# A change to a kernel

A Trainium2 kernel in raw Bass. Each change is traced through the code before it is run; then its result is given, and at the end why.

## The inputs

From the reference program:

~~~python
kernel_name = 'mk_adaln_d2_jaxref_r8_ba14d4'
~~~

The reference program's inputs, by name, type and shape:

~~~text
L0_attn_x: float32 [32, 256, 128]
L0_attn_Wq: float32 [128, 128]
L0_attn_Wk: float32 [128, 128]
L0_attn_Wv: float32 [128, 128]
L0_attn_Wo: float32 [128, 128]
L0_attn_ln_g: float32 [128]
L0_attn_ln_b: float32 [128]
L0_attn_head_scales: float32 [8]
L0_attn_head_dirs: float32 [8, 3]
L0_ffn_gate_w: bfloat16 [32, 128]
L0_ffn_bias: float32 [32]
L0_ffn_W1: bfloat16 [32, 128, 64]
L0_ffn_W3: bfloat16 [32, 128, 64]
L0_ffn_W2: bfloat16 [32, 64, 128]
L0_ffn_sw1: bfloat16 [64, 128]
L0_ffn_sw3: bfloat16 [64, 128]
L0_ffn_sw2: bfloat16 [128, 64]
L0_c: float32 [32, 128]
L0_wmod: float32 [128, 768]
L1_attn_Wk: float32 [128, 128]
L1_attn_bk: float32 [128]
L1_attn_Wq: float32 [128, 128]
L1_attn_bq: float32 [128]
L1_attn_Wv: float32 [128, 128]
L1_attn_bv: float32 [128]
L1_attn_Wbeta: float32 [16, 128]
L1_attn_bbeta: float32 [16]
L1_attn_conv_k: float32 [128, 4]
L1_attn_conv_q: float32 [128, 4]
L1_attn_conv_v: float32 [128, 4]
L1_attn_rms_w: float32 [8]
L1_attn_Wout: float32 [128, 128]
L1_attn_bout: float32 [128]
L1_ffn_norm_scale: float32 [128]
L1_ffn_w_router: float32 [8, 128]
L1_ffn_w_up: float32 [8, 704, 128]
L1_ffn_w_down: float32 [8, 128, 352]
L1_c: float32 [32, 128]
L1_wmod: float32 [128, 768]
~~~

## The kernel

This version passes the check below. Parts that the changes do not touch are left out, as marked.

~~~python
from contextlib import ExitStack
import numpy as np
import concourse.bass as bass
from concourse import mybir
F32 = mybir.dt.float32
BF16 = mybir.dt.bfloat16
U32 = mybir.dt.uint32
ALU = mybir.AluOpType
ACT = mybir.ActivationFunctionType
AX = mybir.AxisListType
B, T, D = 32, 256, 128
N = B * T
LN_EPS = 1e-5
RMS_EPS = 1e-6
CH = 512
# ... lines 16 to 26 left out
E1, HID, K1 = 8, 352, 2
# ... lines 28 to 160 left out
RC = CH // SLOT
class Rstd:
    STEPS = 7
# ... lines 164 to 182 left out
def load_phase(nc, dram, g):
    SIDE = PAR * TILES
    LAST = NCH // PAR - 1
    ROOT = Rstd.STEPS
    with Scope(nc, "load") as s:
        rows = s.sb("rows", [128, 4, PAR, TILES, D])
        unit = s.sb("unit", [128, PAR, TILES, D])
# ... lines 190 to 197 left out
        shift = s.sb("shift", [128, 2, 2 * SIDE])
# ... lines 199 to 202 left out
        c = s.sems("ln_in stats moments v guess newton shift")
        k = [s.sems("rows_in0 rows_in1 rows_in2 rows_in3 unit by_channel modulated by_token unit2 by_channel2 xn x_turned passed", par) for par in range(PAR)]
# ... lines 205 to 207 left out
        both = range(PAR)
# ... lines 209 to 212 left out
        def _(sp):
            for i in range(0, LAST + 1):
                for par in both:
                    if i > 3:
                        sp.wait_ge(k[par].unit, i - 3)
# ... lines 218 to 223 left out
        def _(pe):
# ... lines 225 to 232 left out
            def channels(i):
                for par in both:
                    pe.wait_ge(k[par].unit, i + 1)
# ... lines 236 to 269 left out
        def _(act):
            def modulate(i):
                for par in both:
# ... lines 273 to 276 left out
                    for j in range(BPC):
                        b = batch(i, par, j)
                        last = nc.scalar.activation(h[:, i % 3, par, j * T:(j + 1) * T], channel[par][:, j * T:(j + 1) * T],
                                                    ACT.Identity, scale=g.mod[:, 0, 1, bass.ds(b, 1)],
                                                    bias=g.mod[:, 0, 0, bass.ds(b, 1)])
                    last.then_inc(k[par].modulated, 1)
            def norm2(i):
                run = i + 1
                act.wait_ge(c.shift, run + 1)
                for par in both:
# ... lines 287 to 289 left out
                    for r in range(TILES):
                        j = SIDE + par * TILES + r
                        last = nc.scalar.activation(unit2[:, par, r, :], token[par][:, 128 * r:128 * r + 128], ACT.Identity,
                                                    scale=y[:, run % 2, j:j + 1], bias=shift[:, run % 2, j:j + 1])
                    last.then_inc(k[par].unit2, 1)
            def affine(i):
                for par in both:
                    act.wait_ge(k[par].by_channel2, i + 1)
                    nc.scalar.activation(g.xnT[:, cols(i, par)], channel2[par][:, :], ACT.Identity,
                                         scale=ln[:, 0:1], bias=ln[:, 1:2]).then_inc(k[par].xn, 1)
# ... lines 300 to 308 left out
        def _(dve):
# ... lines 310 to 321 left out
            def roots(run, first, done):
                some = slice(first, 2 * SIDE)
                dve.wait_ge(c.stats, done)
                if run > 0:
                    dve.wait_ge(c.shift, run)
                for j in range(first, 2 * SIDE):
                    last = nc.vector.bn_aggr(moments[:, j, :], stats[:, j, :])
                last.then_inc(c.moments, 1)
                dve.wait_ge(c.moments, run + 1)
                nc.vector.tensor_scalar(v[:, some], moments[:, some, 1], LN_EPS, None, ALU.add).then_inc(c.v, 1)
                dve.wait_ge(c.v, run + 1)
                if run > 1:
                    for par in both:
                        dve.wait_ge(k[par].unit, min(run + 1, LAST + 1))
                        dve.wait_ge(k[par].unit2, run - 1)
                root = y[:, run % 2, some]
                nc.vector.tensor_scalar(root.bitcast(mybir.dt.int32), v[:, some].bitcast(mybir.dt.int32),
                                        -0.5, Rstd.MAGIC, ALU.mult, ALU.add).then_inc(c.guess, 1)
                dve.wait_ge(c.guess, run + 1)
                refine_roots(nc, dve, root, t[:, some], v[:, some], c.newton, ROOT * run)
                dve.wait_ge(c.newton, ROOT * (run + 1))
                nc.vector.scalar_tensor_tensor(shift[:, run % 2, some], moments[:, some, 0], -1.0, root, ALU.mult, ALU.mult)\
                    .then_inc(c.shift, 1)
# ... lines 345 to 365 left out
        def _(pool):
            def norm(i, run, first):
                pool.wait_ge(c.shift, run + 1)
                for par in both:
# ... lines 370 to 376 left out
                    last.then_inc(k[par].unit, 1)
# ... lines 378 to 386 left out
def attention_phase(nc, dram, g):
    with Scope(nc, "attn") as s:
# ... lines 389 to 421 left out
        k = s.sems("w_in cleared ones share_ready q_made k_made v_made rows_made kp_made tq tk q_ready k_ready v_turned"
                   " rows_copied less_qp kp_copied ran_max ran_min ga_made gb_made less_max geo_cols geo_own"
                   " recip coef weighted combined summed out_made x_done")
        by_bank = [s.sems("scored max_read att_exp", n) for n in range(BANKS)]
# ... lines 426 to 429 left out
        def _(sp):
            sp.dma_start(w[:, :, :], dram["w_attn"]).then_inc(k.w_in, 16)
            sp.dma_start(wo[:, :], dram["wo"]).then_inc(k.w_in, 16)
            sp.dma_start(dirs[:, :, :], dram["dirs"]).then_inc(k.w_in, 16)
            sp.dma_start(hs[:, :], dram["hs"]).then_inc(k.w_in, 16)
        @block.tensor
        def _(pe):
            pe.wait_ge(k.w_in, 64)
# ... lines 438 to 464 left out
            def scores(b, par, gr):
                pe.wait_ge(by_group[gr].q_diag, b + 1)
                pe.wait_ge(k.k_ready, b + 1)
                for bank in range(BANKS):
# ... lines 469 to 479 left out
                    last.then_inc(by_bank[bank].scored, 1)
# ... lines 481 to 513 left out
        def _(act):
            act.wait_ge(k.cleared, 2)
            def geo_exps(b, par, gr):
# ... lines 517 to 519 left out
                for n in range(1, KB):
                    nc.scalar.activation(p_geo[:, gr, EARLY_OFF[n]:EARLY_OFF[n + 1]],
                                         kp_wide[:, par, gr, 0:n, :].rearrange("p n i -> p (n i)"), ACT.Exp,
                                         scale=geo_cols[:, par, 0, n, gr:gr + 1], bias=geo_cols[:, par, 1, n, gr:gr + 1])
# ... lines 524 to 535 left out
            def front(b, par):
# ... lines 537 to 542 left out
                nc.scalar.activation(less_qp[:, :], q_rows_ps[:, 0:T], ACT.Copy, scale=-1.0).then_inc(k.less_qp, 1)
# ... lines 544 to 558 left out
        def _(dve):
# ... lines 560 to 564 left out
            dve.wait_ge(k.w_in, 64)
# ... lines 566 to 599 left out
            def read_max(b, gr):
                for bank in range(BANKS):
                    dve.wait_ge(by_bank[bank].scored, GROUPS * b + gr + 1)
# ... lines 603 to 629 left out
            def coefs(b):
# ... lines 631 to 635 left out
                nc.vector.tensor_tensor(grouped, grouped, share[:, :, :].rearrange("p g s -> p (g s)")[:, :, None]
                                        .to_broadcast([128, 2 * GROUPS, KB]), ALU.mult).then_inc(k.coef, 1)
# ... lines 638 to 677 left out
        def _(pool):
# ... lines 679 to 681 left out
            def combine(b):
                pool.wait_ge(k.coef, b + 1)
                nc.gpsimd.tensor_tensor(ow[:, :, :, :].rearrange("p g n d -> p (g n) d"),
                                        oT[:, :, :, 0:DH0].rearrange("p g n d -> p (g n) d"),
                                        coef[:, :, :].rearrange("p g n -> p (g n)")[:, :, None]
                                        .to_broadcast([128, 2 * GROUPS * KB, DH0]), ALU.mult).then_inc(k.weighted, 1)
# ... lines 688 to 692 left out
            def add_turned(b, par):
# ... lines 694 to 699 left out
                if b > 1:
                    for bank in range(BANKS):
                        pool.wait_ge(by_bank[bank].scored, GROUPS * (b - 1))
# ... lines 703 to 709 left out
            def spread_queries(b, par):
                pool.wait_ge(k.q_ready, b + 1)
                for gr in range(GROUPS):
                    if b > 0:
                        for bank in range(BANKS):
                            pool.wait_ge(by_bank[bank].scored, GROUPS * (b - 1) + gr + 1)
# ... lines 716 to 752 left out
    def __call__(self, ins, wait=True):
# ... lines 754 to 762 left out
def route_phase(nc, dram, g):
    SIDE = PAR * TILES
    CHOICES = SIDE * K0
    LAST = NCH // PAR - 1
# ... lines 767 to 769 left out
    with Scope(nc, "route") as s:
        gate_w = s.sb("gate_w", [128, E0], BF16)
        gate_wf = s.sb("gate_wf", [128, E0])
        bias = s.sb("bias", [128, E0])
        iota = s.sb("iota", [128, CAP], BF16)
        before = s.sb("before", [128, 128], BF16)
# ... lines 776 to 779 left out
        unit = s.sb("unit", [128, PAR * CH])
        turned_var = s.sb("turned_var", [128, PAR * RC, SLOT])
        root_v = s.sb("root_v", [128, PAR * RC])
        root_y = s.sb("root_y", [128, PAR * RC])
# ... lines 784 to 805 left out
        mid = s.ps("mid", (128, PAR * CH))
        var = s.ps("var", (128, PAR * CH))
        logits, counts, slots_ps = s.ps("logits"), s.ps("counts"), s.ps("slots_ps")
        c = s.sems("w_in zeroed consts cleared zero_out centered squared var var_turned v guess newton inv unit modulated"
# ... lines 810 to 813 left out
        STEPS = 2 * SIDE + 11
        MASKED = 2 * SIDE + 5
        ROOT = Rstd.STEPS
# ... lines 817 to 822 left out
        def _(sp):
            sp.dma_start(gate_w[:, :], dram["gate_w"]).then_inc(c.w_in, 16)
            sp.dma_start(bias[:, :], dram["gate_bias"].to_broadcast([128, E0])).then_inc(c.w_in, 16)
# ... lines 826 to 831 left out
            for i in range(0, LAST + 1):
                sp.wait_ge(c.rows_read, i + 1)
# ... lines 834 to 840 left out
        def _(pe):
            pe.wait_ge(c.consts, 5)
            nc.tensor.matmul(slots_ps[:, 0:3 * E0], zero_bf[:, :], zero_bf[:, 0:3 * E0], start=True, stop=False)
            def center(i):
                pe.wait_ge(c.unit, i)
# ... lines 846 to 848 left out
            def variance(i):
                pe.wait_ge(c.squared, i + 1)
                pe.wait_ge(c.rows_read, i)
# ... lines 852 to 901 left out
        def _(act):
            def squares(i):
                act.wait_ge(c.centered, i + 1)
                act.wait_ge(c.var, i)
                nc.scalar.activation(sq[:, :], mid[:, :], ACT.Square).then_inc(c.squared, 1)
            def modulate(i):
                act.wait_ge(c.unit, i + 1)
                for j in range(PAR * BPC):
                    b = i * (PAR * BPC) + j
                    last = nc.scalar.activation(g.xnT[:, bass.ds(b * T, T)], unit[:, j * T:(j + 1) * T], ACT.Identity,
                                                scale=g.mod[:, 0, 4, bass.ds(b, 1)], bias=g.mod[:, 0, 3, bass.ds(b, 1)])
# ... lines 913 to 919 left out
            def copy_rows(i):
# ... lines 921 to 923 left out
                nc.scalar.activation(rows[:, i % 2, :, 0:D], var[:, :].rearrange("p (j c) -> p j c", c=D), ACT.Copy).then_inc(c.rows_read, 1)
# ... lines 925 to 969 left out
        def _(dve):
# ... lines 971 to 974 left out
            nc.vector.tensor_copy(before[:, :], g.t("before")).then_inc(c.consts, 1)
            nc.vector.tensor_copy(ones[:, :], g.t("ones")).then_inc(c.consts, 1)
            nc.vector.tensor_copy(iota[:, :], g.t("iota")[:, 0:CAP]).then_inc(c.cleared, 1)
            dve.wait_ge(c.w_in, 32)
            nc.vector.tensor_copy(gate_wf[:, :], gate_w[:, :]).then_inc(c.consts, 1)
            dve.wait_ge(c.cleared, 2)
            def norm(i):
# ... lines 982 to 992 left out
                dve.wait_ge(c.newton, ROOT * (i + 1))
                if i > 0:
                    dve.wait_ge(c.unit, i)
                nc.vector.transpose(inv[:, :].rearrange("p (n i) -> p n i", i=SLOT),
                                    root_y[:, :, None].to_broadcast([128, PAR * RC, SLOT])).then_inc(c.inv, 1)
# ... lines 998 to 1000 left out
                nc.vector.tensor_tensor(unit[:, :], mid[:, :], inv[:, :], ALU.mult).then_inc(c.unit, 1)
# ... lines 1002 to 1035 left out
            def rank(i):
                dve.wait_ge(c.mask, i + 1)
                nc.vector.tensor_tensor(place[:, :, :], counts[:, 0:SIDE * E0].rearrange("p (j e) -> p j e", e=E0),
                                        base[:, None, :].to_broadcast([128, SIDE, E0]), ALU.add).then_inc(c.placed, 1)
# ... lines 1040 to 1073 left out
def experts_phase(nc, dram, g):
    LAST = E0 // PAR - 1
    AHEAD = 8
    with Scope(nc, "exp") as s:
# ... lines 1078 to 1096 left out
        c = s.sems("w_in sw_ready w13 w2 turned x_copied up gate hid down y up_s gate_s hid_s shared x_done added0 added1")
# ... lines 1098 to 1101 left out
        def _(sp):
            sp.dma_start(sw_bf[:, :, :], dram["sw13"]).then_inc(c.w_in, 16)
            sp.dma_start(sw2_bf[:, :], dram["sw2"]).then_inc(c.w_in, 16)
            sp.dma_start(w13_bf[:, :, :], dram["w13"]).then_inc(c.w_in, 16)
            sp.dma_start(w2_bf[:, :, :], dram["w2"]).then_inc(c.w_in, 16)
# ... lines 1107 to 1173 left out
        def _(act):
            def copy_x(i):
                act.wait_ge(c.turned, i + 1)
                act.wait_ge(c.up, i)
                nc.scalar.activation(xgT[:, :, :].rearrange("p n t -> p (n t)"), turned[:, 0:PAR * 128], ACT.Copy).then_inc(c.x_copied, 1)
# ... lines 1179 to 1187 left out
            act.wait_ge(c.w_in, 64)
            nc.scalar.activation(sw2[:, :], sw2_bf[:, :], ACT.Copy).then_inc(c.sw_ready, 1)
            nc.scalar.activation(w2[:, :, :], w2_bf[:, :, :], ACT.Copy).then_inc(c.w2, 1)
# ... lines 1191 to 1198 left out
        def _(dve):
            dve.wait_ge(c.w_in, 64)
# ... lines 1201 to 1233 left out
def project_phase(nc, dram, g):
    LEAD = CONV - 1
    HEADS = H1
    SUMS = PAR * TILES * HEADS
    ROOT = Rstd.STEPS
    SIDE = PAR * TILES
    RING = 4
    with Scope(nc, "proj") as s:
# ... lines 1242 to 1244 left out
        bias = s.sb("bias", [128, 4])
# ... lines 1246 to 1251 left out
        root_y = s.sb("root_y", [128, SIDE + 2 * SUMS])
        root_t = s.sb("root_t", [128, SIDE + 2 * SUMS])
        shift = s.sb("shift", [128, PAR * TILES])
        unit = s.sb("unit", [128, PAR, TILES, D])
# ... lines 1256 to 1266 left out
        sums = s.ps("sums", (128, 512))
        wide = s.ps("wide")
        c = s.sems("w_in wide zeroed picks stats moments norm_v own guess newton shift length inv_made narrow narrow_out"
                   " tapped tap_added")
        k = [s.sems("rows_in summed turned x_added x_out by_token unit by_channel modulated made0 made1 made2 made3"
# ... lines 1272 to 1274 left out
        LAST = NCH // PAR - 1
        cols = lambda i, par: bass.ds(i * (PAR * CH) + par * CH, CH)
        both = range(PAR)
# ... lines 1278 to 1281 left out
        def _(sp):
            for dst, name in ((w[:, :, :], "w1_qkv"), (wb[:, :], "w_beta"), (bias[:, :], "b1"), (taps[:, :, :], "taps")):
                sp.dma_start(dst, dram[name]).then_inc(c.w_in, 16)
# ... lines 1285 to 1297 left out
        def _(pe):
# ... lines 1299 to 1314 left out
            def channels(i):
                for par in both:
                    pe.wait_ge(k[par].unit, i + 1)
# ... lines 1318 to 1344 left out
            def sum_squares(i, n):
                if n == 0 and i > 0:
                    pe.wait_ge(c.own, i)
                for par in both:
                    pe.wait_ge((k[par].sq0, k[par].sq1)[n], i + 1)
                    for r in range(TILES):
                        first = n * SUMS + par * TILES + r
                        last = nc.tensor.matmul(sums[:, first:first + SUMS - PAR * TILES + 1:PAR * TILES], sq[:, par, 128 * r:128 * r + 128],
# ... lines 1353 to 1409 left out
        def _(act):
            act.wait_ge(c.wide, 2)
            act.wait_ge(c.zeroed, 1)
            def norm(i):
                act.wait_ge(c.shift, i + 1)
                for par in both:
# ... lines 1416 to 1418 left out
                    for r in range(TILES):
                        j = par * TILES + r
                        last = nc.scalar.activation(unit[:, par, r, :], front[par][:, 128 * r:128 * r + 128], ACT.Identity,
                                                    scale=root_y[:, j:j + 1], bias=shift[:, j:j + 1])
                    last.then_inc(k[par].unit, 1)
            def modulate(i):
                for par in both:
# ... lines 1426 to 1428 left out
                    for j in range(BPC):
                        b = i * (PAR * BPC) + par * BPC + j
                        last = nc.scalar.activation(h3[:, par, j * T:(j + 1) * T], front[par][:, j * T:(j + 1) * T],
                                                    ACT.Identity, scale=g.mod[:, 1, 1, bass.ds(b, 1)],
                                                    bias=g.mod[:, 1, 0, bass.ds(b, 1)])
                    last.then_inc(k[par].modulated, 1)
            def pads(i, n):
                for par in both:
# ... lines 1437 to 1444 left out
                    nc.scalar.activation(pad[:, par, n, :, LEAD:LEAD + T], result[:, :].rearrange("p (b t) -> p b t", t=T),
                                         ACT.Identity, bias=bias[:, n:n + 1])
                    nc.scalar.activation(kept[n][:, cols(i, par)], result[:, :], ACT.Identity, scale=taps[:, n, LEAD:CONV],
                                         bias=last_bias[:, n:n + 1])\
# ... lines 1449 to 1458 left out
            def rates(i):
                for par in both:
# ... lines 1461 to 1464 left out
                    nc.scalar.activation(rate[:, i % 2, par, :], made[2 + par][:, :], ACT.Sigmoid, bias=bias[:, 3:4])\
# ... lines 1466 to 1472 left out
            def narrow(i):
# ... lines 1474 to 1477 left out
                nc.scalar.activation(inv_t[:, :, :].rearrange("p n t -> p (n t)"), wide[:, 0:256], ACT.Copy).then_inc(c.narrow_out, 1)
            def tap_values(i):
                for tap in range(LEAD):
                    for par in both:
# ... lines 1482 to 1485 left out
                        nc.scalar.activation(tapped[:, use % RING], pad[:, par, 2, :, tap:tap + T], ACT.Copy,
                                             scale=taps[:, 2, tap:tap + 1]).then_inc(c.tapped, 1)
# ... lines 1488 to 1508 left out
        def _(dve):
            nc.vector.memset(pad[:, :, :, :, 0:LEAD], 0.0).then_inc(c.zeroed, 1)
            dve.wait_ge(c.w_in, 64)
            nc.vector.tensor_copy(wb_wide[:, :, :], wb[:, :, None].to_broadcast([128, H1, DH1])).then_inc(c.wide, 1)
            nc.vector.tensor_tensor(last_bias[:, :], bias[:, 0:3], taps[:, :, LEAD], ALU.mult).then_inc(c.wide, 1)
# ... lines 1514 to 1522 left out
            def statistics(i):
# ... lines 1524 to 1529 left out
                if i > 0:
                    for par in both:
                        dve.wait_ge(k[par].unit, i)
# ... lines 1533 to 1535 left out
            def roots(run, norm, lengths):
                some = slice(0 if norm is not None else SIDE, SIDE + 2 * SUMS if lengths is not None else SIDE)
                if norm is not None:
                    dve.wait_ge(c.moments, norm + 1)
                    nc.vector.tensor_scalar(root_v[:, 0:SIDE], moments[:, :, 1], LN_EPS, None, ALU.add).then_inc(c.norm_v, 1)
                    dve.wait_ge(c.norm_v, norm + 1)
                if lengths is not None:
                    for par in both:
                        dve.wait_ge(k[par].sums0, lengths + 1)
                        dve.wait_ge(k[par].sums1, lengths + 1)
                    if lengths > 0:
                        dve.wait_ge(c.length, 3 * lengths)
                    nc.vector.tensor_scalar(root_v[:, SIDE:], sums[:, 0:2 * SUMS], 1e-30, None, ALU.max).then_inc(c.own, 1)
                    dve.wait_ge(c.own, lengths + 1)
                nc.vector.tensor_scalar(root_y[:, some].bitcast(mybir.dt.int32), root_v[:, some].bitcast(mybir.dt.int32),
                                        -0.5, Rstd.MAGIC, ALU.mult, ALU.add).then_inc(c.guess, 1)
                dve.wait_ge(c.guess, run + 1)
                refine_roots(nc, dve, root_y[:, some], root_t[:, some], root_v[:, some], c.newton, ROOT * run)
                dve.wait_ge(c.newton, ROOT * (run + 1))
                if norm is not None:
                    nc.vector.scalar_tensor_tensor(shift[:, :], moments[:, :, 0], -1.0, root_y[:, 0:SIDE], ALU.mult, ALU.mult)\
                        .then_inc(c.shift, 1)
# ... lines 1558 to 1568 left out
            def invert(i):
# ... lines 1570 to 1572 left out
                nc.vector.tensor_tensor(flat, root_v[:, SIDE:], root_y[:, SIDE:], ALU.mult).then_inc(c.length, 1)
# ... lines 1574 to 1579 left out
                nc.vector.tensor_tensor(queries, queries, g.t("inv_weight_t")[:, None, :]
                                        .to_broadcast([128, HEADS * PAR * BPC, T // 128]), ALU.mult).then_inc(c.inv_made, 1)
            def scale(i, n, par):
# ... lines 1583 to 1585 left out
            def scales(i):
                scale(i, 0, 0)
                scale(i, 0, 1)
                scale(i, 1, 1)
                scale(i, 1, 0)
            add_experts(0)
            statistics(0)
            roots(0, 0, None)
            for i in range(0, LAST + 1):
# ... lines 1595 to 1599 left out
                roots(i + 1, i + 1 if i < LAST else None, i - 1 if i > 0 else None)
# ... lines 1601 to 1605 left out
            roots(LAST + 2, None, LAST)
# ... lines 1607 to 1655 left out
def delta_phase(nc, dram, g):
# ... lines 1657 to 1661 left out
    QUAD = 4
# ... lines 1663 to 1668 left out
    with Scope(nc, "delta") as s:
        W = s.sb("W", [128, RING, DH1, B])
        sW = s.sb("sW", [128, RING, COLS])
        A = s.sb("A", [128, 8, COLS])
# ... lines 1673 to 1753 left out
        def _(act):
            def rates(i, group):
# ... lines 1756 to 1759 left out
                nc.scalar.activation(b_ps[group % 2][:, 0:GT * B].rearrange("p (t b) -> p t b", b=B),
                                     by_token(g.bT, first, GT), ACT.Copy).then_inc(k.b_in, 1)
            def own_values(group, d):
# ... lines 1763 to 1765 left out
                ins = nc.scalar.activation(v_own[:, group % AHEAD, d], by_token(g.vT, GT * group, GT), ACT.Copy,
                                           scale=g.t("less_own")[:, d:d + 1])
                if d == DH1 - 1:
                    ins.then_inc(k.v_in, 1)
            def scale(step):
# ... lines 1771 to 1773 left out
                nc.scalar.activation(sW[:, step % RING, :], W[:, step % RING].rearrange("p d b -> p (d b)"), ACT.Copy,
                                     scale=g.t("step")[:, bass.ds(step, 1)]).then_inc(k.scaled, 1)
            def evacuate(quad, parity):
                act.wait_ge(k.out_made, quad + 1)
                nc.scalar.activation(by_token(g.vT, QUAD * quad, QUAD),
                                     out_ps[parity][:, 0:QUAD * B].rearrange("p (t b) -> p t b", b=B), ACT.Copy)\
# ... lines 1780 to 1787 left out
            def body(i):
                for pp in range(8):
# ... lines 1790 to 1796 left out
                    if pair > 0:
                        scale(2 * pair - 2)
                        scale(2 * pair - 1)
# ... lines 1800 to 1802 left out
            scale(T - 2)
            scale(T - 1)
# ... lines 1805 to 1807 left out
        def _(dve):
# ... lines 1809 to 1822 left out
            def product(i, pp, h):
# ... lines 1824 to 1828 left out
                state = W[:, (2 * pp - 1) % RING, :, some(h)][:, None, :, :].to_broadcast([128, 2, DH1, HALF])
                rate = b_ps[pp // 4][:, 2 * (pp % 4) * B:(2 * (pp % 4) + 2) * B].rearrange("p (t b) -> p t b", b=B)
                nc.vector.tensor_tensor(m1[:, h], state, rate[:, :, None, some(h)].to_broadcast([128, 2, DH1, HALF]),
                                        ALU.mult).then_inc(by_half[h].m1, 1)
            def change(i, pp, h):
                pair = 8 * i + pp
                dve.wait_ge(by_half[h].u, pair + 1)
                key = by_token(g.kT, 2 * pair, 2)[:, :, None, some(h)].to_broadcast([128, 2, DH1, HALF])
# ... lines 1837 to 1869 left out
        def _(pool):
# ... lines 1871 to 1877 left out
            def body(i):
                for t in range(BODY):
# ... lines 1880 to 1886 left out
                    if t % QUAD == QUAD - 1:
# ... lines 1888 to 1892 left out
                        sums = A[:, first:first + QUAD].rearrange("p t (d b) -> p t d b", d=DH1)
                        query = by_token(g.qT, step - (QUAD - 1), QUAD)[:, :, None, :].to_broadcast([128, QUAD, DH1, B])
                        nc.gpsimd.tensor_tensor(m3[:, t // QUAD % 2], sums, query, ALU.mult).then_inc(k.m3, 1)
            bodies(pool, body)
def mix_phase(nc, dram, g):
    I32 = mybir.dt.int32
    HEADS = H1
    SIDE = PAR * TILES
    ROOT = Rstd.STEPS
    RMS, NORM, HEAD = slice(0, SIDE), slice(SIDE, 2 * SIDE), slice(2 * SIDE, 2 * SIDE + SIDE * HEADS)
# ... lines 1903 to 1905 left out
    LAST = NCH // PAR - 1
    PIECES = 4
    with Scope(nc, "mix") as s:
# ... lines 1909 to 1915 left out
        root_y = s.sb("root_y", [128, 2, HEAD.stop])
        root_t = s.sb("root_t", [128, HEAD.stop])
        shift = s.sb("shift", [128, 2, SIDE])
# ... lines 1919 to 1921 left out
        mixed = s.sb("mixed", [128, PAR, CH])
        unit = s.sb("unit", [128, PAR, TILES, D])
# ... lines 1924 to 1937 left out
        before = s.sb("before", [128, 128], BF16)
# ... lines 1939 to 1952 left out
        place_of = s.sb("place_of", [128, SIDE, K1])
        base = s.sb("base", [128, E1])
        mid = [s.ps(f"mid{par}") for par in range(PAR)]
        front = [s.ps(f"front{par}") for par in range(PAR)]
# ... lines 1957 to 1963 stand in the diff
                   " logits scored route mask placed counted owned ranked exp named slots")
        k = [s.sems("sq0 wide on out_made mixed x_added by_token unit by_channel modulated sq2 turned rows_read skipped",
                    par) for par in range(PAR)]
        sent = list(s.sems("sent_even sent_odd").values())
        block = s.block()
        cols = lambda i, par: bass.ds(i * (PAR * CH) + par * CH, CH)
        both = range(PAR)
        @block.sync
        def _(sp):
            for dst, name in ((w_out[:, :], "w1_out"), (router[:, :], "router"), (per_channel[:, :], "cols1")):
                sp.dma_start(dst, dram[name]).then_inc(c.w_in, 16)
# ... lines 1975 to 1988 left out
        @block.tensor
        def _(pe):
            pe.wait_ge(c.w_ready, 2)
            pe.wait_ge(c.consts, 5)
# ... lines 1993 to 2000 stand in the diff
                        first = par * TILES + r
                        last = nc.tensor.matmul(head_sums[:, first:first + 128 - SIDE + 1:SIDE], sq[:, 0, par, 128 * r:128 * r + 128],
                                                g.t("same_head")[:, 0:128:DH1], start=True, stop=True)
                last.then_inc(c.heads, 1)
            def narrow(i):
# ... lines 2006 to 2011 stand in the diff
                for par in both:
                    if i > 0:
                        pe.wait_ge(k[par].mixed, i)
                    for r in range(TILES):
                        last = nc.tensor.matmul(mid[par][:, 128 * r:128 * r + 128], pick[:, par * TILES + r, :], inv_t[:, :],
                                                start=True, stop=True)
                    last.then_inc(k[par].wide, 1)
            def project_out(i, par):
                pe.wait_ge(k[par].on, i + 1)
                nc.tensor.matmul(mid[par][:, :], w_out[:, :], on[:, par, :], start=True, stop=True).then_inc(k[par].out_made, 1)
# ... lines 2022 to 2030 left out
            def channels(i, par):
                pe.wait_ge(k[par].unit, i + 1)
                for r in range(TILES):
                    last = nc.tensor.transpose(front[par][:, 128 * r:128 * r + 128], unit[:, par, r, :], g.t("ident"))
                last.then_inc(k[par].by_channel, 1)
            def router_and_rows(i):
                if i > 0:
                    pe.wait_ge(c.counted, i)
                for par in both:
                    pe.wait_ge(k[par].modulated, i + 1)
                    if i > 0:
                        pe.wait_ge(k[par].rows_read, i)
# ... lines 2043 to 2048 left out
            def sum_rows(i):
                if i > 0:
                    pe.wait_ge(c.sums_read, i)
                for par in both:
                    pe.wait_ge(k[par].sq2, i + 1)
                    for r in range(TILES):
                        j = par * TILES + r
                        last = nc.tensor.matmul(row_sums[:, j:j + 1], sq[:, 1, par, 128 * r:128 * r + 128],
                                                g.t("ones")[:, 0:1], start=True, stop=True)
                last.then_inc(c.row_sums, 1)
            def count(i):
# ... lines 2060 to 2063 left out
                flat = mask[:, :, :].rearrange("p j e -> p (j e)")
                WIDTH = (SIDE + 1) * E1
                nc.tensor.matmul(counts, before[:, :], flat, start=True, stop=False)
                for d in range(1, SIDE + 1):
                    last = nc.tensor.matmul(counts[:, d * E1:WIDTH], ones[:, :], flat[:, 0:WIDTH - d * E1],
# ... lines 2069 to 2089 stand in the diff
                    back(b + 1)
                if 0 <= b <= LAST:
                    sum_rows(b)
# ... lines 2093 to 2099 stand in the diff
                for par in both:
                    nc.scalar.activation(sq[:, 0, par, :], g.vT[:, cols(i, par)], ACT.Square).then_inc(k[par].sq0, 1)
            def narrow(i):
                act.wait_ge(c.narrow, i + 1)
                if i > 0:
                    for par in both:
                        act.wait_ge(k[par].wide, i)
                nc.scalar.activation(inv_t[:, :], narrow_ps, ACT.Copy).then_inc(c.narrow_out, 1)
            def norm(i):
                act.wait_ge(c.shift, i + 1)
                for par in both:
                    act.wait_ge(k[par].by_token, i + 1)
                    if i > 0:
                        act.wait_ge(k[par].by_channel, i)
# ... lines 2114 to 2121 stand in the diff
                if i > 0:
                    act.wait_ge(k[par].x_added, i)
                nc.scalar.activation(mixed[:, par, :], mid[par][:, :], ACT.Identity, bias=per_channel[:, 1:2])\
                    .then_inc(k[par].mixed, 1)
            def modulate(i, par):
# ... lines 2127 to 2130 left out
                for j in range(BPC):
                    b = i * (PAR * BPC) + par * BPC + j
                    last = nc.scalar.activation(h4[:, par, j * T:(j + 1) * T], front[par][:, j * T:(j + 1) * T],
                                                ACT.Identity, scale=g.mod[:, 1, 4, bass.ds(b, 1)],
                                                bias=g.mod[:, 1, 3, bass.ds(b, 1)])
                last.then_inc(k[par].modulated, 1)
            def square(i):
                if i > 0:
                    act.wait_ge(c.row_sums, i)
                for par in both:
                    act.wait_ge(k[par].modulated, i + 1)
# ... lines 2142 to 2148 stand in the diff
                        act.wait_ge(done, 16 * SIDE * K1 // 2 * (i - 1))
                for r in range(TILES):
# ... lines 2151 to 2157 stand in the diff
                nc.scalar.activation(ex[:, :, :], less[:, :, :], ACT.Exp).then_inc(c.exp, 1)
            def scale_up(n):
                if n == 0:
                    act.wait_ge(c.up_in, 16)
                some = g.w_up[:, n * (2 * E1 // PIECES):(n + 1) * (2 * E1 // PIECES), :]
# ... lines 2163 to 2168 stand in the diff
                if 0 <= b <= LAST:
                    norm(b)
                if b >= 1:
                    copy_rows(b - 1, 0)
                for par in both:
# ... lines 2174 to 2176 left out
                        modulate(b, par)
                if 0 <= b <= LAST:
                    square(b)
                if b >= 1:
                    copy_rows(b - 1, 1)
# ... lines 2182 to 2189 stand in the diff
            nc.vector.tensor_scalar(w_out[:, :], w_out[:, :], per_channel[:, 0:1], None, ALU.mult).then_inc(c.w_ready, 1)
            nc.vector.tensor_scalar(router[:, :], router[:, :], per_channel[:, 2:3], None, ALU.mult).then_inc(c.w_ready, 1)
            nc.vector.tensor_copy(before[:, :], g.t("before")).then_inc(c.consts, 1)
            nc.vector.tensor_copy(ones[:, :], g.t("ones")).then_inc(c.consts, 1)
# ... lines 2194 to 2198 left out
            def roots(run, heads, norm, rms):
                some = slice(RMS.start if rms is not None else NORM.start if norm is not None else HEAD.start,
                             HEAD.stop if heads is not None else NORM.stop if norm is not None else RMS.stop)
                now = run % 2
                if run > 0:
                    dve.wait_ge(c.newton, ROOT * run)
                if rms is not None:
                    dve.wait_ge(c.row_sums, rms + 1)
                    nc.vector.tensor_scalar(root_v[:, RMS], row_sums, 1.0 / D, RMS_EPS, ALU.mult, ALU.add).then_inc(c.sums_read, 1)
                    dve.wait_ge(c.sums_read, rms + 1)
                if norm is not None:
                    dve.wait_ge(c.moments, norm + 1)
                    nc.vector.tensor_scalar(root_v[:, NORM], moments[:, :, 1], LN_EPS, None, ALU.add).then_inc(c.norm_v, 1)
                    dve.wait_ge(c.norm_v, norm + 1)
                if heads is not None:
                    dve.wait_ge(c.heads, heads + 1)
                    nc.vector.tensor_scalar(root_v[:, HEAD], head_sums, 1.0 / DH1, RMS_EPS, ALU.mult, ALU.add)\
                        .then_inc(c.heads_read, 1)
                    dve.wait_ge(c.heads_read, heads + 1)
# ... lines 2218 to 2227 stand in the diff
                dve.wait_ge(c.guess, run + 1)
                refine_roots(nc, dve, y, root_t[:, some], root_v[:, some], c.newton, ROOT * run)
                dve.wait_ge(c.newton, ROOT * (run + 1))
                if norm is not None:
                    nc.vector.scalar_tensor_tensor(shift[:, now, :], moments[:, :, 0], -1.0, root_y[:, now, NORM], ALU.mult, ALU.mult)\
                        .then_inc(c.shift, 1)
            def scale_heads(i):
                for par in both:
                    dve.wait_ge(k[par].wide, i + 1)
                    if i > 0:
                        dve.wait_ge(k[par].out_made, i)
                    nc.vector.tensor_tensor(on[:, par, :], mid[par][:, :], g.vT[:, cols(i, par)], ALU.mult).then_inc(k[par].on, 1)
            def add_mixed(i):
                dve.wait_ge(c.x_first if i == 0 else c.x_rest, 16)
                for par in both:
                    dve.wait_ge(k[par].mixed, i + 1)
                    for j in range(BPC):
                        b = i * (PAR * BPC) + par * BPC + j
                        x = g.keptT[:, bass.ds(b * T, T)]
                        last = nc.vector.scalar_tensor_tensor(x, mixed[:, par, j * T:(j + 1) * T],
                                                              g.mod[:, 1, 2, bass.ds(b, 1)], x, ALU.mult, ALU.add)
                    last.then_inc(k[par].x_added, 1)
# ... lines 2250 to 2267 left out
                                                              g.mod[:, 1, 5, bass.ds(b, 1)], x, ALU.mult, ALU.add)
                    last.then_inc(k[par].skipped, 1)
            def choose(i):
                then = Chain(dve, c.route, ROUTE, i)
# ... lines 2272 to 2278 stand in the diff
                    then(nc.vector.tensor_tensor(tied[:, :, :], scores[:, :, :], best[:, :, n:n + 1].to_broadcast([128, SIDE, E1]),
                                                 ALU.is_equal))
                    then(nc.vector.tensor_tensor(tied[:, :, :], tied[:, :, :], from_end[:, None, :].to_broadcast([128, SIDE, E1]),
                                                 ALU.mult))
                    if n == 0:
                        if i > 0:
                            dve.wait_ge(c.exp, i)
                        then(nc.vector.tensor_tensor(less[:, :, 0:E1], scores[:, :, :], best[:, :, 0:1].to_broadcast([128, SIDE, E1]),
                                                     ALU.subtract), wait=False)
                    then(nc.vector.tensor_reduce(first[:, :], tied[:, :, :], AX.X, ALU.max))
                    then(nc.vector.tensor_tensor(onehot[:, :, n, :], tied[:, :, :], first[:, :, None].to_broadcast([128, SIDE, E1]),
# ... lines 2290 to 2293 left out
                then(nc.vector.tensor_tensor(less[:, :, E1:E1 + K1], best[:, :, :], best[:, :, 0:1].to_broadcast([128, SIDE, K1]),
# ... lines 2295 to 2297 left out
                with nc.allow_low_precision(reason="sums of one-hot rows are 0 or 1"):
                    then(nc.vector.tensor_tensor(mask[:, 0:SIDE, :], onehot[:, :, 0, :], onehot[:, :, 1, :], ALU.add), wait=False)
                return then
            def rank(i):
# ... lines 2302 to 2304 left out
                nc.vector.tensor_tensor(place[:, :, :], counts[:, 0:SIDE * E1].rearrange("p (j e) -> p j e", e=E1),
                                        base[:, None, :].to_broadcast([128, SIDE, E1]), ALU.add).then_inc(c.placed, 1)
                dve.wait_ge(c.placed, i + 1)
                nc.vector.tensor_tensor(base[:, :], base[:, :], counts[:, SIDE * E1:(SIDE + 1) * E1], ALU.add).then_inc(c.counted, 1)
                nc.vector.tensor_tensor(own[:, :, :, :], onehot[:, :, :, :], place[:, :, None, :].to_broadcast([128, SIDE, K1, E1]),
# ... lines 2310 to 2314 left out
            def share(i, then):
# ... lines 2316 to 2318 left out
                then(nc.vector.tensor_tensor(g.gate1[:, tiles(i), :], ex[:, :, E1:E1 + K1], total[:, :, None].to_broadcast([128, SIDE, K1]),
                                             ALU.mult))
            def tile_table():
# ... lines 2322 to 2330 left out
                table(nc.vector.tensor_tensor(past[:, :, :], g.t("iota")[:, :, None].to_broadcast([128, TILES1, E1]),
                                              ends[:, None, :].to_broadcast([128, TILES1, E1]), ALU.is_ge))
                table(nc.vector.tensor_reduce(of_tile[:, :], past[:, :, :], AX.X, ALU.add))
                table(nc.vector.tensor_scalar(g.tile_expert[:, :], of_tile[:, :], E1 - 1.0, None, ALU.min), wait=False)
# ... lines 2335 to 2351 stand in the diff
                    statistics(b + 1)
                if 0 <= b <= LAST:
                    skip(b)
        @block.gpsimd
        def _(pool):
# ... lines 2357 to 2369 left out
            def send(i):
# ... lines 2371 to 2381 left out
                for par in both:
                    pool.wait_ge(k[par].rows_read, i + 1)
# ... lines 2384 to 2395 left out
def ffn_phase(nc, dram, g):
# ... lines 2397 to 2401 left out
    with Scope(nc, "ffn") as s:
# ... lines 2403 to 2470 left out
        def _(act):
            def copy_x(n):
# ... lines 2473 to 2476 left out
                nc.scalar.activation(xgT[:, n % 4, :], x_ps[par][:, 0:128], ACT.Copy).then_inc(k[par].x_copied, 1)
            def bring_gate(n):
# ... lines 2479 to 2481 left out
                nc.scalar.activation(w_up[:, n % 4, 1, 0:HID], g.w_up[:, bass.ds(e * 2 + 1, 1), :].rearrange("c o h -> c (o h)"),
                                     ACT.Copy).then_inc(k[n % 2].w_gate, 1)
# ... lines 2484 to 2529 left out
def combine_phase(nc, dram, g, out):
    with Scope(nc, "comb") as s:
        rows = s.sb("rows", [128, PAR, K1, TILES, D])
        part = s.sb("part", [128, PAR, K1, TILES, D])
        mixed = s.sb("mixed", [128, PAR, TILES, D])
# ... lines 2535 to 2538 left out
        k = [s.sems("in0 in1 part0 part1 mixed turned y back copied out", par) for par in range(PAR)]
# ... lines 2540 to 2542 left out
        both = range(PAR)
# ... lines 2544 to 2553 left out
        def _(pe):
            for i in range(0, NCH // PAR):
                for par in both:
                    pe.wait_ge(k[par].mixed, i + 1)
                    pe.wait_ge(k[par].y, i)
                    for r in range(TILES):
                        last = nc.tensor.transpose(by_channel[par][:, 128 * r:128 * r + 128], mixed[:, par, r, :], g.t("ident"))
# ... lines 2561 to 2569 left out
        def _(act):
            for i in range(0, NCH // PAR):
                for par in both:
                    act.wait_ge(k[par].back, i + 1)
                    act.wait_ge(k[par].out, 16 * i)
                    nc.scalar.activation(done[:, par].rearrange("p r c -> p (r c)"), by_row[par][:, :], ACT.Copy)\
# ... lines 2576 to 2582 left out
        def _(dve):
            for i in range(0, NCH // PAR):
                for c in range(K1):
                    for par in both:
                        dve.wait_ge((k[par].in0, k[par].in1)[c], 16 * (i + 1))
                        share = g.gate1[:, bass.ds(i * (PAR * TILES) + par * TILES, TILES), c:c + 1]
                        nc.vector.tensor_tensor(part[:, par, c], rows[:, par, c], share.to_broadcast([128, TILES, D]), ALU.mult)\
                            .then_inc((k[par].part0, k[par].part1)[c], 1)
                for par in both:
# ... lines 2592 to 2594 left out
                    nc.vector.tensor_tensor(mixed[:, par], part[:, par, 0], part[:, par, 1], ALU.add).then_inc(k[par].mixed, 1)
# ... lines 2596 to 2648 left out
def build(nc, dram, out):
# ... lines 2650 to 2652 left out
    with ExitStack() as ctx:
# ... lines 2654 to 2661 left out
        g.mod = ctx.enter_context(nc.sbuf_tensor("mod", [128, 2, 6, B], F32))
# ... lines 2663 to 2702 left out
~~~

## The check

Each version is built for the chip and then run in the instruction-level simulator with its race detector on. The run must end, and the outputs must be finite and agree with the reference within bounds. A version can fail by a data race, a semaphore race, a deadlock, NaN or inf, wrong values, a read of memory that it has not written, or a refusal by the build. The simulator fills memory that was never written with NaN and refuses most reads of bytes that still belong to an earlier tile.

## Change 1, to the kernel above

~~~diff
--- before.py
+++ after.py
@@ -1957,7 +1957,7 @@
         rowt = [s.ps(f"rowt{par}") for par in range(PAR)]
         small = s.ps("small")
         sums = s.ps("sums")
-        head_sums, narrow_ps, row_sums = sums[:, 0:128], sums[:, 128:256], sums[:, 256:256 + SIDE]
+        head_sums, narrow_ps, row_sums = sums[:, 0:128], mid[0][:, 0:128], sums[:, 256:256 + SIDE]
         logits, counts = small[:, 0:SIDE * E1], small[:, SIDE * E1:(2 * SIDE + 1) * E1]
         c = s.sems("w_in w_ready x_first x_rest up_in up_scaled down_in consts picks region filled spare_in fills_in table ids_made"
                    " heads heads_read row_sums sums_read norm_v guess newton shift stats moments narrow narrow_out"
@@ -1993,8 +1993,8 @@
             def sum_heads(i):
                 if i > 0:
                     pe.wait_ge(c.heads_read, i)
-                if i > 2:
-                    pe.wait_ge(c.sums_read, i - 2)
+                if i > 3:
+                    pe.wait_ge(c.sums_read, i - 3)
                 for par in both:
                     pe.wait_ge(k[par].sq0, i + 1)
                     for r in range(TILES):
@@ -2006,6 +2006,7 @@
                 pe.wait_ge(c.newton, ROOT * (i + 1))
                 if i > 0:
                     pe.wait_ge(c.narrow_out, i)
+                    pe.wait_ge(k[0].mixed, i)
                 nc.tensor.transpose(narrow_ps, root_y[:, i % 2, HEAD], g.t("ident")).then_inc(c.narrow, 1)
             def widen(i):
                 pe.wait_ge(c.narrow_out, i + 1)
@@ -2069,21 +2070,20 @@
                                             start=False, stop=d == SIDE)
                 last.then_inc(c.mask, 1)
             sum_heads(0)
+            sum_heads(1)
             for b in range(-1, LAST + 2):
                 if b + 1 <= LAST:
                     if b == -1:
                         pe.wait_ge(c.picks, SIDE)
                     narrow(b + 1)
                     widen(b + 1)
-                if b == -1:
-                    sum_heads(1)
                 for par in both:
                     if b + 1 <= LAST:
                         project_out(b + 1, par)
                     if 0 <= b <= LAST:
                         channels(b, par)
-                if b >= 0 and b + 2 <= LAST:
-                    sum_heads(b + 2)
+                if b + 3 <= LAST:
+                    sum_heads(b + 3)
                 if b >= 1:
                     count(b - 1)
                 if b + 1 <= LAST:
@@ -2093,7 +2093,6 @@
                     router_and_rows(b)
         @block.scalar
         def _(act):
-            act.wait_ge(c.w_in, 48)
             def head_squares(i):
                 if i > 0:
                     act.wait_ge(c.heads, i)
@@ -2114,8 +2113,8 @@
                     for r in range(TILES):
                         j = par * TILES + r
                         last = nc.scalar.activation(unit[:, par, r, :], front[par][:, 128 * r:128 * r + 128], ACT.Identity,
-                                                    scale=root_y[:, (i + 1) % 2, SIDE + j:SIDE + j + 1],
-                                                    bias=shift[:, (i + 1) % 2, j:j + 1])
+                                                    scale=root_y[:, i % 2, SIDE + j:SIDE + j + 1],
+                                                    bias=shift[:, i % 2, j:j + 1])
                     last.then_inc(k[par].unit, 1)
             def add_bias(i, par):
                 act.wait_ge(k[par].out_made, i + 1)
@@ -2142,7 +2141,7 @@
                     nc.scalar.activation(sq[:, 1, par, :], h4[:, par, :], ACT.Square).then_inc(k[par].sq2, 1)
             def copy_rows(i, par):
                 if par == 0:
-                    act.wait_ge(c.newton, ROOT * (i + 3))
+                    act.wait_ge(c.newton, ROOT * (i + 4))
                 act.wait_ge(k[par].turned, i + 1)
                 if i > 1:
                     for done in sent:
@@ -2151,7 +2150,7 @@
                     j = par * TILES + r
                     last = nc.scalar.activation(rows[:, i % 2, par, r, :, 0:D],
                                                 rowt[par][:, None, 128 * r:128 * r + 128].to_broadcast([128, K1, D]),
-                                                ACT.Copy, scale=root_y[:, i % 2, j:j + 1])
+                                                ACT.Copy, scale=root_y[:, (i + 1) % 2, j:j + 1])
                 last.then_inc(k[par].rows_read, 1)
             def exps(i):
                 act.wait_ge(c.route, ROUTE * i + MASKED)
@@ -2163,6 +2162,8 @@
                 nc.scalar.activation(some, some, ACT.Copy, scale=per_channel[:, 2:3]).then_inc(c.up_scaled, 1)
             head_squares(0)
             head_squares(1)
+            head_squares(2)
+            act.wait_ge(c.w_in, 48)
             for b in range(-1, LAST + 2):
                 if b + 1 <= LAST:
                     narrow(b + 1)
@@ -2182,8 +2183,8 @@
                     exps(b - 1)
                 if 0 <= b < PIECES:
                     scale_up(b)
-                if b + 3 <= LAST:
-                    head_squares(b + 3)
+                if b + 4 <= LAST:
+                    head_squares(b + 4)
         @block.vector
         def _(dve):
             dve.wait_ge(c.w_in, 48)
@@ -2218,10 +2219,10 @@
                 if run > 1:
                     dve.wait_ge(c.narrow, min(run - 1, LAST + 1))
                     for par in both:
-                        if run > 2:
-                            dve.wait_ge(k[par].unit, min(run - 2, LAST + 1))
                         if run > 3:
-                            dve.wait_ge(k[par].rows_read, run - 3)
+                            dve.wait_ge(k[par].unit, min(run - 3, LAST + 1))
+                        if run > 4:
+                            dve.wait_ge(k[par].rows_read, run - 4)
                 y = root_y[:, now, some]
                 nc.vector.tensor_scalar(y.bitcast(I32), root_v[:, some].bitcast(I32), -0.5, Rstd.MAGIC, ALU.mult, ALU.add)\
                     .then_inc(c.guess, 1)
@@ -2272,7 +2273,7 @@
                 for par in both:
                     dve.wait_ge(k[par].turned, i + 1)
                 nc.vector.tensor_tensor(score[:, :, :], logits.rearrange("p (j e) -> p j e", e=E1),
-                                        root_y[:, i % 2, RMS][:, :, None].to_broadcast([128, SIDE, E1]), ALU.mult).then_inc(c.scored, 1)
+                                        root_y[:, (i + 1) % 2, RMS][:, :, None].to_broadcast([128, SIDE, E1]), ALU.mult).then_inc(c.scored, 1)
                 dve.wait_ge(c.scored, i + 1)
                 def first_best(scores, n):
                     then(nc.vector.tensor_reduce(best[:, :, n], scores[:, :, :], AX.X, ALU.max))
@@ -2335,17 +2336,23 @@
                 table(nc.vector.tensor_tensor(past[:, :, :], past[:, :, :], jump[:, None, :].to_broadcast([128, TILES1, E1]), ALU.mult))
                 table(nc.vector.tensor_reduce(first_row[:, :], past[:, :, :], AX.X, ALU.add))
                 table(nc.vector.scalar_tensor_tensor(g.tile_row[:, :], g.t("iota"), 128.0, first_row[:, :], ALU.mult, ALU.add))
+            def round_of_roots(b):
+                roots(b + 2, b + 2 if b + 2 <= LAST else None, b if 0 <= b <= LAST else None, b - 1 if b >= 1 else None)
+            round_of_roots(-2)
             for b in range(-1, LAST + 2):
-                roots(b + 1, b + 1 if b + 1 <= LAST else None, b if 0 <= b <= LAST else None, b - 1 if b >= 1 else None)
+                if b >= 0:
+                    round_of_roots(b)
+                if b + 1 <= LAST:
+                    scale_heads(b + 1)
+                if b == -1:
+                    round_of_roots(b)
                 then = choose(b - 1) if b >= 1 else None
                 if b + 1 <= LAST:
-                    scale_heads(b + 1)
+                    add_mixed(b + 1)
                 if b >= 1:
                     rank(b - 1)
                 if b == LAST + 1:
                     tile_table()
-                if b + 1 <= LAST:
-                    add_mixed(b + 1)
                 if b >= 1:
                     share(b - 1, then)
                 if b + 1 <= LAST:
~~~

### Trace

1. Hunks in order.
   - `narrow_ps` moves from bank `sums` to `mid[0][:, 0:128]`.
   - PE `sum_heads` waits `sums_read` i-3 instead of i-2.
   - PE `narrow` gains `k[0].mixed` >= i.
   - PE order: `sum_heads(0)` and `(1)` come first, then `sum_heads(b + 3)` in the loop.
   - ACT: the `w_in` wait moves below three `head_squares`; the loop does `head_squares(b + 4)`.
   - Parities: `norm` takes i%2; `copy_rows` takes (i+1)%2 with `newton` ROOT*(i+4); the score takes (i+1)%2.
   - DVE guards in `roots` become unit run-3 and rows_read run-4.
   - DVE order: `round_of_roots(-2)` is added, `scale_heads` comes before `choose`, and `add_mixed` before `rank`.

2. Which run holds which data? The loop bounds for the 32 batches give LAST = 7 (N = 8192, CH = 512, 16 chunks, two per trip). `round_of_roots(b)` is run b+2, with heads b+2, norm b and rms b-1.
   - Run 0: heads 0. Run 1: heads 1. Run 2: heads 2, norm 0. Run 3: heads 3, norm 1, rms 0.
   - Run 7: heads 7, norm 5, rms 4. Run 8: norm 6, rms 5. Run 9: norm 7, rms 6. Run 10: rms 7.
   
   Slices: run 0 and 1 take HEAD only, run 2 NORM to HEAD, runs 3 to 7 all, 8 and 9 RMS to NORM, 10 RMS. No slice covers a column whose `root_v` was not written in that run.

3. Do the readers use the matching half? Heads i sit at i%2, and `narrow` reads `root_y[:, i % 2, HEAD]` after `newton` 7(i+1), the end of run i. Norm i is run i+2, so i%2; `shift[:, now, :]` has the same parity, and `c.shift` i+1 counts norms only. Rms i is run i+3, so (i+1)%2; `copy_rows` waits 7(i+4), the end of run i+3. For i = 7 that is 77, and eleven runs give exactly 77. `choose(b - 1)` reads b%2 after run b+2 has ended on its own queue with a `newton` wait. All agree.

4. Are halves overwritten too early? Run r overwrites run r-2.
   - HEAD: heads r-2, guarded by `narrow` >= r-1.
   - NORM and `shift`: norm r-4, whose ACT reader gives unit r-3; the guard is `min(run - 3, LAST + 1)` from run 4. Run 4 waits 1, that is norm 0, which run 2 wrote.
   - RMS: rms r-5, reader `copy_rows(r-5)` gives rows_read r-4, guarded from run 5. The first RMS write is run 3, so run 5 is the first overwrite.
   
   The score read is closed by `dve.wait_ge(c.scored, i + 1)`. The looser counts are exactly sufficient.

5. Can PE and DVE meet in bank `sums`? The Trainium skill, PSUM page, makes any two engines on one bank and quadrant a collision, even on other columns, so each pair must be ordered.
   - `sum_heads(i)` waits `heads_read` i, incremented in run i-1 after that run's `sums_read` for rms i-4. That already covers `sums_read` i-3, so the loosened wait is consistent.
   - The next DVE read is rms i-3 in run i, waiting `row_sums` i-2. PE issues `sum_rows(i-3)` in trip i-3, after `sum_heads(i)`, and matmuls complete in program order. Closed. For i = 0, 1, 2 the first read in run i is the heads read, after `c.heads` i+1.

6. Can `sum_rows(b)` meet the heads read of run b+2? For b up to 4, `sum_heads(b + 3)` stands before it and waits `heads_read` b+3. For b = 5 no such call exists, and `sums_read` 5 may arrive before run 7 reads `head_sums`. However `sum_rows(5)` waits sq2 6, which waits modulated 6, which follows unit 6, which needs `c.shift` 6, the last instruction of run 7. That chain orders it. Its end reads in runs 8 to 10 are of `row_sums` alone, and `sums_read` covers them.

7. Is `mid[0]` free for the transpose? Its users are widen (PE), `scale_heads` (DVE read), `project_out` (PE) and `add_bias` (ACT read). `project_out(i-1)` waits `on` i, `add_bias(i-1, 0)` waits `out_made` i, and increments `mixed` to i. `narrow(i)` now waits `k[0].mixed` i, so all former readers are done. The ACT copy of `narrow_ps` raises `narrow_out`, and `widen(i)` waits i+1 before overwriting. `mid[0]` is 512 fp32 wide, and the transposed result occupies 128 columns of it. Every matmul into it has start=True with one-shot groups, so cleared bits hurt nothing.

8. Does the start hang?
   - PE `sum_heads(0)` needs sq0 1, from ACT `head_squares(0)`, now without `w_in`. It reads only `g.vT` and writes `sq`; `per_channel` is first used after the moved `w_in` wait.
   - DVE run 0 reads the heads: `heads_read` 1. PE `sum_heads(1)` proceeds with sq0 2, since `head_squares(1)` waits heads 1. `head_squares(2)` waits heads 2, which follows.
   - PE trip -1: `narrow(0)` on newton 7, ACT copies, widen; DVE `scale_heads(0)` comes before run 1, so `project_out(0)` goes on. Run 1 then takes heads 2.
   - PE `sum_heads(2)` waits `heads_read` 2 and sq0 3: both supplied. ACT `head_squares(3)` waits heads 3, supplied by it. `add_mixed(0)` gets mixed 1.

9. Middle trip b = 3.
   - DVE run 5 waits narrow 4, unit 2, rows_read 1, `row_sums` 3 (PE trip 2), heads 6 (PE trip 2, `sum_heads(5)`), all from earlier trips.
   - PE `narrow(4)` needs newton 35 (run 4), mixed 4 (ACT trip 2).
   - ACT norm(3) needs shift 4 from run 5; `copy_rows(2, 0)` needs newton 42, also run 5, and turned 3 from PE trip 2.
   - DVE `scale_heads(4)` needs wide 5, which PE widen(4) gives without run 5. `choose(2)` needs turned 3.
   - `add_mixed(4)` needs mixed 5, which `project_out(4)` and ACT give; PE `channels(3, 0)` between the two projections needs only unit 4.
   - `rank(2)` needs mask 3: PE reaches `count(2)` after `sum_heads(6)`, needing `heads_read` 6 (run 5) and sq0 7 (ACT trip 2). `router_and_rows(3)` waits counted 3, which follows.
   
   No cycle appears.

10. Last trips. `head_squares` covers 0 to 2, then 3 to 7 for b = -1 to 3; `sum_heads` covers 0, 1, then 2 to 7 for b = -1 to 4. No index is doubled or missed. Trip 8 waits narrow 8, unit 7, rows_read 6: all reachable. `statistics(b + 1)` stands in trip b, so `moments` norm+1 is met before run b+3.

11. Does moving `add_mixed` and `scale_heads` around `choose` break a chain? They touch `mid`, `on`, `mixed` and `keptT`; `choose` and `rank` touch routing buffers and bank `small`. The `then` object is passed to `share` as before, and its count is not changed by others. The bodies of `back`, `skip`, `count` and the ACT lines placing `add_bias` are left out, so their own waits are not judged.

12. Weighing: indices, parities, overwrite guards and start order all agree. The riskiest new access is the transpose into `mid[0]`, closed by `pe.wait_ge(k[0].mixed, i)`; next is `sum_rows(5)` against run 7's heads read, closed through `c.shift`. The forecast is a pass, with the unseen waits as the remaining risk.

Verdict before the run: it passes the check (chance of passing: 87 in 100).

### Result

The version passed the check. It also gave the right result on a Trainium2 chip.

## Why change 1 passed

A near version failed with a data race:

~~~text
PsumBankConflict: PSUM bank conflict (core 0): DVE READ(mix_sums) and the earlier PE WRITE(mix_sums) both use PSUM bank 7, partitions 0-31, and nothing orders them: the earlier instruction is PE instruction #4138 and engine DVE is only synchronized with PE instructions through #4137.
Prior Instruction I-22125 :  PE Matmult wait:S[mix_narrow_out]>=1 out=[dt.float32@mix_sums_set+128:[[512, 128], [1, 128]]] in=[dt.float32@tables_sb_set:[[2944, 128], [1, 128]], dt.float32@mix_root_y_set+160:[[288, 128], [1, 128]]] start_tensor_calc=True stop_tensor_calc=True is_transpose=True tile_size=(128, 128) tile_position=(0, 0)  update:S[mix_narrow]++1
[cut]
~~~

From that version to this one:

~~~diff
--- before.py
+++ after.py
@@ -1958,5 +1958,5 @@
         small = s.ps("small")
         sums = s.ps("sums")
-        head_sums, narrow_ps, row_sums = sums[:, 0:128], sums[:, 128:256], sums[:, 256:256 + SIDE]
+        head_sums, narrow_ps, row_sums = sums[:, 0:128], mid[0][:, 0:128], sums[:, 256:256 + SIDE]
         logits, counts = small[:, 0:SIDE * E1], small[:, SIDE * E1:(2 * SIDE + 1) * E1]
         c = s.sems("w_in w_ready x_first x_rest up_in up_scaled down_in consts picks region filled spare_in fills_in table ids_made"
@@ -2007,4 +2007,5 @@
                 if i > 0:
                     pe.wait_ge(c.narrow_out, i)
+                    pe.wait_ge(k[0].mixed, i)
                 nc.tensor.transpose(narrow_ps, root_y[:, i % 2, HEAD], g.t("ident")).then_inc(c.narrow, 1)
             def widen(i):
~~~

The fragile place is where `narrow(i)` puts its transpose. The head roots and the head sums run one trip further ahead; norm and rms stay in their trips. PE now issues `sum_heads(2)` before `narrow(1)`, so `c.heads` at 3 no longer tells DVE that `narrow(1)` has finished. `narrow(1)` itself waits only `newton` 14, which run 1 supplies, and `narrow_out` 1 from ACT, so nothing separates it from run 2's read of `head_sums`.

The near version still had `narrow_ps` in `sums[:, 128:256]`. Its message blames a PE transpose waiting `S[mix_narrow_out]>=1`, reading `mix_root_y_set+160` (144 + 16, half 1, HEAD) and writing `mix_sums_set+128`. That is `narrow(1)`. The DVE side is likely run 2's `head_sums` read. Different columns do not help: the PSUM skill page gives the rule by bank and quadrant, and the message applies it to bank 7. In the old kernel `sum_heads(2)` came after `narrow(1)`, so the `heads` wait covered it.

Here `mid[0][:, 0:128]` takes the transpose out of that bank, and `pe.wait_ge(k[0].mixed, i)` places it after `add_bias(i-1, 0)`, the last reader of `mid[0]`. `widen(i)` waits `narrow_out` i+1 before writing over it.

The trace in hindsight. The forecast was right. Step 7 decided it, with steps 5 and 6 for what stays in `sums`. Steps 2 to 4 recount correctly: norm i is run i+2, rms i is run i+3, and `copy_rows(7)` meets 77 after eleven runs. Step 6's chain also holds, since `c.shift` 6 ends run 7.

The trace did not show why the transpose had to leave `sums`: `sum_heads(2)` now precedes `narrow(1)`. Step 11 left the bodies of `back`, `skip` and `count` and the lines around `add_bias` open. The pass settles those for the simulator, and the right result on the chip agrees.

To carry over. When a PE producer is moved ahead of another PE write into the same PSUM bank, check whether the producer's semaphore was what ordered that other write against DVE reads. If the write moves to another bank, find the wait that covers that bank's last reader.
